# A change to a kernel

A Trainium2 kernel in Tile for eight cores. Each change is traced through the code before it is run; then its result is given, and at the end why.

## The inputs

From the reference program:

~~~python
kernel_name = 'mk_decoder_postln_d1_seqx_r4_a57417'
~~~

The reference program's inputs, by name, type and shape, before any split over the cores:

~~~text
x: bfloat16 [16, 256, 256]
ctx_1024: bfloat16 [16, 77, 256]
L0_attn_w_qkv: bfloat16 [768, 256]
L0_attn_w_out: bfloat16 [256, 256]
L0_attn_b_out: bfloat16 [256]
L0_xattn_Wq: bfloat16 [256, 256]
L0_xattn_bq: bfloat16 [256]
L0_xattn_Wk: bfloat16 [256, 256]
L0_xattn_bk: bfloat16 [256]
L0_xattn_Wv: bfloat16 [256, 256]
L0_xattn_bv: bfloat16 [256]
L0_ffn_ln1_weight: bfloat16 [256]
L0_ffn_ln1_bias: bfloat16 [256]
L0_ffn_ln2_weight: bfloat16 [256]
L0_ffn_ln2_bias: bfloat16 [256]
L0_ffn_qkv_weight: bfloat16 [384, 256]
L0_ffn_proj_weight: bfloat16 [256, 256]
L0_ffn_router_weight: bfloat16 [8, 256]
L0_ffn_moe_w1: bfloat16 [8, 256, 512]
L0_ffn_moe_w2: bfloat16 [8, 512, 256]
~~~

## The kernel

This version passes the check below.

~~~python
import numpy as np
import ml_dtypes
from concourse import mybir, bass
BF = mybir.dt.bfloat16
F32 = mybir.dt.float32
U32 = mybir.dt.uint32
AF = mybir.ActivationFunctionType
ALU = mybir.AluOpType
AX = mybir.AxisListType
EPS = 1e-5
ALL = [list(range(8))]
def input_shard_spec():
    b = ("core_a", "core_b", "hbm")
    return {"x": (b, None, None), "ctx_1024": (b, None, None)}
def _constants():
    p = np.arange(128)
    ident = np.eye(128)
    hmask = (p[:, None] // 16 == p[None, :] // 16).astype(np.float64)
    jt = np.arange(64) // 16
    kmask = np.where(p[:, None] < 64, 0.25, 1.0) * (p[:, None] // 16 % 4 == jt[None, :])
    seq = np.array([2 * (o % 8) + o // 8 for o in range(16)])
    neg = np.zeros((128, 128))
    neg[:16, :] = np.where(seq[:, None] > seq[p % 16][None, :], -1e30, 0.0)
    hot = np.zeros((128, 512))
    hot[:16, :] = np.arange(16)[:, None] == (np.arange(512)[None, :] % 16)
    cb = np.concatenate([hmask, kmask, neg, hot], 1).astype(ml_dtypes.bfloat16)
    eps = np.tile(np.array([[EPS, EPS * EPS, 1e-6, -1.0]]), (128, 1))
    iota = np.tile(np.arange(8)[None, :], (128, 1))
    cf = np.concatenate([eps, iota], 1).astype(np.float32)
    return ident.astype(ml_dtypes.bfloat16), cb, cf
def kernel(tc, ins, outs):
    nc = tc.nc
    out = outs[0]
    V, A, T, P, SP = nc.vector, nc.scalar, nc.tensor, nc.gpsimd, nc.sync
    id_np, cb_np, cf_np = _constants()
    id_d = nc.inline_tensor(id_np, name="id_tab")
    cb_d = nc.inline_tensor(cb_np, name="cb_tab")
    cf_d = nc.inline_tensor(cf_np, name="cf_tab")
    with (
        tc.sbuf_pool(name="sb", bufs=1) as sb,
        tc.sbuf_pool(name="wk", bufs=2) as wk,
        tc.psum_pool(name="ps", bufs=1) as pp,
    ):
        def psA(name, shape, dt=F32):
            return pp.tile(shape, dt, tag="A", bufs=3, name=name)
        def psH(name, shape, dt=F32):
            return pp.tile(shape, dt, tag="H", bufs=3, name=name)
        def psY(name, shape, dt=F32):
            return pp.tile(shape, dt, tag="Y", bufs=2, name=name)
        turn = [0]
        def psB(name, shape, dt=F32):
            turn[0] += 1
            return (psY if turn[0] % 5 in (2, 4) else psH)(name, shape, dt)
        t_in = sb.tile
        ident_t = t_in([128, 128], BF, name="ident")
        x_sb = t_in([128, 2, 2, 256], BF, name="x_sb")
        wkv = t_in([128, 4, 256], BF, name="wkv")
        wqq = t_in([128, 2, 256], BF, name="wqq")
        cb = t_in([128, 832], BF, name="cb")
        cf = t_in([128, 12], F32, name="cf")
        ctx = t_in([77, 2, 256], BF, name="ctx")
        wq = t_in([128, 2, 256], BF, name="wq")
        wkk = t_in([128, 2, 256], BF, name="wkk")
        wv = t_in([128, 2, 256], BF, name="wv")
        wo = t_in([128, 2, 256], BF, name="wo")
        vec = t_in([10, 128], BF, name="vec")
        brow = t_in([1, 2, 256], BF, name="brow")
        wf = t_in([128, 3, 256], BF, name="wf")
        wp = t_in([128, 2, 256], BF, name="wp")
        wr = t_in([8, 256], BF, name="wr")
        w1 = t_in([128, 8, 2, 512], BF, name="w1")
        w2 = t_in([128, 8, 4, 256], BF, name="w2")
        def rows(k):
            return ins[k].rearrange("(t p) c -> p t c", p=128)
        A.dma_start(out=ident_t[:], in_=id_d[:, :])
        SP.dma_start(out=x_sb[:, 0], in_=ins["x"][:, 0:128, :].rearrange("s p c -> p s c"))
        A.dma_start(out=wkv[:], in_=rows("L0_attn_w_qkv")[:, 2:6])
        SP.dma_start(out=x_sb[:, 1], in_=ins["x"][:, 128:256, :].rearrange("s p c -> p s c"))
        A.dma_start(out=wqq[:], in_=rows("L0_attn_w_qkv")[:, 0:2])
        SP.dma_start(out=cf[:], in_=cf_d[:, :])
        SP.dma_start(out=cb[:], in_=cb_d[:, :])
        SP.dma_start(out=wo[:], in_=rows("L0_attn_w_out"))
        SP.dma_start(out=wkk[:], in_=rows("L0_xattn_Wk"))
        SP.dma_start(out=wq[:], in_=rows("L0_xattn_Wq"))
        SP.dma_start(out=ctx[:], in_=ins["ctx_1024"].rearrange("s k c -> k s c"))
        P.dma_start(out=brow[:, 0, :], in_=ins["L0_attn_b_out"].rearrange("(o c) -> o c", o=1))
        for i, k in enumerate(["L0_xattn_bq", "L0_ffn_ln1_weight", "L0_ffn_ln1_bias", "L0_ffn_ln2_weight", "L0_ffn_ln2_bias"]):
            P.dma_start(out=vec[2 * i:2 * i + 2, :], in_=ins[k].rearrange("(t p) -> t p", p=128))
        P.dma_start(out=brow[:, 1, :], in_=ins["L0_xattn_bv"].rearrange("(o c) -> o c", o=1))
        SP.dma_start(out=wv[:], in_=rows("L0_xattn_Wv"))
        SP.dma_start(out=wf[:], in_=rows("L0_ffn_qkv_weight"))
        SP.dma_start(out=wp[:], in_=rows("L0_ffn_proj_weight"))
        SP.dma_start(out=wr[:], in_=ins["L0_ffn_router_weight"][:, :])
        for e in range(0, 8, 2):
            SP.dma_start(out=w1[:, e:e + 2], in_=ins["L0_ffn_moe_w1"][e:e + 2].rearrange("e (t p) f -> p e t f", p=128))
            SP.dma_start(out=w2[:, e:e + 2], in_=ins["L0_ffn_moe_w2"][e:e + 2].rearrange("e (t p) c -> p e t c", p=128))
        ident = ident_t[:]
        hmask = cb[:, 0:128]
        kmask = cb[:, 128:192]
        negm = cb[0:16, 192:320]
        hot = cb[0:16, 320:832]
        eps1 = cf[:, 0:1]
        eps2 = cf[:, 1:2]
        eps6 = cf[:, 2:3]
        neg1 = cf[:, 3:4]
        iota8 = cf[:, 4:12]
        A.preload_act_table_set("natural_log_exp_and_others")
        wz = t_in([128, 256], BF, name="wz")
        V.memset(wz[:], 0.5)
        onest = t_in([128, 512], BF, name="onest")
        V.memset(onest[:], 1.0)
        ones = onest[0:1, 0:128]
        mhalf = t_in([128, 8], F32, name="mhalf")
        P.memset(mhalf[:], -0.5)
        ebase = t_in([128, 8], F32, name="ebase")
        P.memset(ebase[:], float(np.e))
        identf_t = t_in([128, 128], F32, name="identf")
        P.tensor_copy(identf_t[:], ident)
        identf = identf_t[:]
        pw = psA("pw", [128, 256])
        for i in range(14):
            T.matmul(pw[:], wz[:, 0:128], wz[:], start=True, stop=True)
        nr = [t_in([128, 2, 256], BF, name=f"nr{h}") for h in range(2)]
        xr = [t_in([128, 2, 256], F32, name=f"xr{h}") for h in range(2)]
        every = [[t_in([128, 8, 256], BF, name=f"every{h}{s}") for s in range(2)] for h in range(2)]
        ev = [0]
        def evac(o, i):
            ev[0] ^= 1
            if ev[0]:
                V.tensor_copy(o, i)
            else:
                A.copy(o, i)
        with tc.collective(
            replica_groups=ALL,
            shared_outs=[t[:] for t in (*nr, *xr, *every[0], *every[1])],
            sems=9,
        ) as cc:
            xT = t_in([128, 2, 512], BF, name="xT")
            for h in range(2):
                pt = psA("pt", [128, 2, 256], BF)
                for s in range(2):
                    for kt in range(2):
                        T.transpose(pt[:, kt, s * 128:(s + 1) * 128], x_sb[:, h, s, kt * 128:(kt + 1) * 128], ident)
                evac(xT[:, :, h * 256:(h + 1) * 256], pt[:])
            wkvT = t_in([128, 2, 512], BF, name="wkvT")
            for kt in range(2):
                pt = psB("ptw", [128, 512], BF)
                for o in range(4):
                    T.transpose(pt[:, o * 128:(o + 1) * 128], wkv[:, o, kt * 128:(kt + 1) * 128], ident)
                evac(wkvT[:, kt, :], pt[:])
            wqT = t_in([128, 2, 256], BF, name="wqT")
            pt = psB("ptw", [128, 2, 256], BF)
            for kt in range(2):
                for o in range(2):
                    T.transpose(pt[:, kt, o * 128:(o + 1) * 128], wqq[:, o, kt * 128:(kt + 1) * 128], ident)
            evac(wqT[:], pt[:])
            def elu1(dst, src):
                e = wk.tile([128, 512], BF, name="elu_e", tag="elu_e")
                A.activation(e[:], src, AF.Exp, bias=neg1)
                V.scalar_tensor_tensor(dst, e[:], 1.0, src, ALU.min, ALU.max)
            k_sb = [t_in([128, 2, 256], BF, name=f"k_sb{h}") for h in range(2)]
            v_sb = [t_in([128, 2, 256], BF, name=f"v_sb{h}") for h in range(2)]
            qT = t_in([128, 2, 512], BF, name="qT")
            for h in range(2):
                pk = psB("pk", [128, 512])
                T.matmul(pk[:], ones, onest[0:1, :], start=True, stop=False, skip_group_check=True)
                for s in range(2):
                    t = (2 * h + s) * 128
                    for kt in range(2):
                        T.matmul(pk[:, s * 256:(s + 1) * 256], xT[:, kt, t:t + 128], wkvT[:, kt, 0:256], start=False, stop=kt == 1, skip_group_check=True)
                elu1(k_sb[h][:].rearrange("p s c -> p (s c)"), pk[:])
            for h in range(2):
                pvv = psA("pvv", [128, 2, 256])
                for s in range(2):
                    t = (2 * h + s) * 128
                    for kt in range(2):
                        T.matmul(pvv[:, s, :], xT[:, kt, t:t + 128], wkvT[:, kt, 256:512], start=kt == 0, stop=kt == 1)
                evac(v_sb[h][:], pvv[:])
            for h in range(2):
                pq = psB("pq", [128, 2, 256])
                T.matmul(pq[:].rearrange("p a t -> p (a t)"), ones, onest[0:1, :], start=True, stop=False, skip_group_check=True)
                for hh in range(2):
                    for kt in range(2):
                        T.matmul(pq[:, hh, :], wqT[:, kt, hh * 128:(hh + 1) * 128], xT[:, kt, h * 256:(h + 1) * 256], start=False, stop=kt == 1, skip_group_check=True)
                elu1(qT[:, h], pq[:].rearrange("p a t -> p (a t)"))
            pks = psA("pks", [128, 4, 128])
            pkv = psA("pkv", [128, 4, 128])
            for dst, rhs in ((pks, None), (pkv, v_sb)):
                for s in range(2):
                    for hh in range(2):
                        c = slice(hh * 128, (hh + 1) * 128)
                        for h in range(2):
                            r = onest[:, 0:128] if rhs is None else rhs[h][:, s, c]
                            T.matmul(dst[:, 2 * s + hh, :], k_sb[h][:, s, c], r, start=h == 0, stop=h == 1)
            ksm = t_in([128, 4, 128], BF, name="ksm")
            kvm = t_in([128, 4, 128], BF, name="kvm")
            V.tensor_tensor(ksm[:], pks[:], hmask.unsqueeze(1).to_broadcast([128, 4, 128]), ALU.mult)
            V.tensor_tensor(kvm[:], pkv[:], hmask.unsqueeze(1).to_broadcast([128, 4, 128]), ALU.mult)
            oT = t_in([128, 2, 2, 256], BF, name="oT")
            def linear(h, ps):
                pd = ps("pd", [128, 2, 2, 128])
                pn = ps("pn", [128, 2, 2, 128])
                for i, (dst, m) in enumerate(((pd, ksm), (pn, kvm))):
                    for hh in range(2):
                        for s in range(2):
                            t = (2 * hh + s) * 128
                            T.matmul(dst[:, hh, s, :], m[:, 2 * s + hh, :], qT[:, h, t:t + 128], start=True, stop=True)
                    if i == 0:
                        yield
                yield
                z = wk.tile([128, 512], F32, name="z", tag="z")
                A.activation(z[:], pd[:].rearrange("p a s t -> p (a s t)"), AF.Ln, bias=eps6)
                A.activation(z[:], z[:], AF.Exp, scale=-1.0)
                yield
                V.tensor_tensor(oT[:, h].rearrange("p a t -> p (a t)"), pn[:].rearrange("p a s t -> p (a s t)"), z[:], ALU.mult)
            woT = t_in([128, 2, 256], BF, name="woT")
            wvT = t_in([128, 2, 256], BF, name="wvT")
            def transposed(src, dst, ps):
                pt = ps("ptw", [128, 2, 256], BF)
                for kt in range(2):
                    for o in range(2):
                        T.transpose(pt[:, kt, o * 128:(o + 1) * 128], src[:, o, kt * 128:(kt + 1) * 128], ident)
                A.copy(dst[:], pt[:])
            ctxT = t_in([128, 2, 154], BF, name="ctxT")
            vT = t_in([128, 10], F32, name="vT")
            vTb = t_in([128, 10], BF, name="vTb")
            mth = t_in([128, 2, 256], BF, name="mth")
            mtl = t_in([128, 2, 256], BF, name="mtl")
            vvh = t_in([128, 2], BF, name="vvh")
            vvl = t_in([128, 2], BF, name="vvl")
            gh = t_in([128, 2, 154], BF, name="gh")
            gl = t_in([128, 2, 154], BF, name="gl")
            vrh = t_in([1, 154], BF, name="vrh")
            vrl = t_in([1, 154], BF, name="vrl")
            def key_prep():
                transposed(wo, woT, psY)
                pt = psH("ptw", [128, 2, 2, 78], BF)
                for kt in range(2):
                    for s in range(2):
                        T.transpose(pt[:, kt, s, 0:77], ctx[:, s, kt * 128:(kt + 1) * 128], ident[0:77, 0:77])
                V.tensor_copy(ctxT[:].rearrange("p a (s k) -> p a s k", s=2), pt[:, :, :, 0:77])
                pt = psH("ptw", [128, 10], BF)
                T.transpose(pt[:], vec[:, :], ident[0:10, 0:10])
                V.tensor_copy(vTb[:], pt[:])
                V.tensor_copy(vT[:], pt[:])
                yield
                pm = psH("pm", [128, 2, 256])
                for ct in range(2):
                    for d in range(2):
                        T.matmul(pm[:, ct, :], wkk[:, d, ct * 128:(ct + 1) * 128], wq[:, d, :], start=d == 0, stop=d == 1)
                yield
                A.copy(mth[:], pm[:])
                yield
                V.tensor_tensor(mtl[:], pm[:], mth[:], ALU.subtract)
                yield
                puv = psH("puv", [128, 2])
                for ct in range(2):
                    for d in range(2):
                        T.matmul(puv[:, ct:ct + 1], wkk[:, d, ct * 128:(ct + 1) * 128], vTb[:, d:d + 1], start=d == 0, stop=d == 1)
                pg = psH("pg", [128, 2, 154])
                for ct in range(2):
                    n = 0
                    for w in (mth, mtl):
                        for c2 in range(2):
                            T.matmul(pg[:, ct, :], w[:, c2, ct * 128:(ct + 1) * 128], ctxT[:, c2, :], start=n == 0, stop=n == 3)
                            n += 1
                yield
                V.tensor_copy(vvh[:], puv[:])
                V.tensor_tensor(vvl[:], puv[:], vvh[:], ALU.subtract)
                yield
                pr = psH("pr", [1, 154])
                n = 0
                for w in (vvh, vvl):
                    for c2 in range(2):
                        T.matmul(pr[:], w[:, c2:c2 + 1], ctxT[:, c2, :], start=n == 0, stop=n == 3)
                        n += 1
                yield
                A.copy(gh[:], pg[:])
                A.copy(vrh[:], pr[:])
                yield
                V.tensor_tensor(gl[:], pg[:], gh[:], ALU.subtract)
                V.tensor_tensor(vrl[:], pr[:], vrh[:], ALU.subtract)
            warm = []
            def moments(srcs, nm, part=None):
                n = len(srcs)
                if part is not None:
                    st, mv = part
                    for i in range(n):
                        V.bn_aggr(mv[:, i, :], st[:, i, :])
                    return mv
                st = wk.tile([128, n, 6], F32, name="st" + nm, tag="st", bufs=4)
                mv = wk.tile([128, n, 2], F32, name="mv" + nm, tag="mv", bufs=6)
                for i, src in enumerate(srcs):
                    V.bn_stats(st[:, i, :], src)
                if nm == "2":
                    return st, mv
                for i in range(n):
                    V.bn_aggr(mv[:, i, :], st[:, i, :])
                return mv
            def neg_mr(mv, r, nm):
                nb = wk.tile([128, 2, 1], F32, name="nb" + nm, tag="nb", bufs=4)
                V.scalar_tensor_tensor(nb[:], mv[:, :, 0:1], -1.0, r, ALU.mult, ALU.mult)
                return nb
            x2f = t_in([128, 2, 2, 256], F32, name="x2f")
            ns = [t_in([128, 2, 256], BF, name=f"ns{h}") for h in range(2)]
            xs = [t_in([128, 2, 256], F32, name=f"xs{h}") for h in range(2)]
            vh = t_in([77, 2, 256], BF, name="vh")
            vl = t_in([77, 2, 256], BF, name="vl")
            def value_prep():
                transposed(wv, wvT, psH)
                yield
                pv = psY("pv", [77, 2, 256])
                for s in range(2):
                    for c2 in range(2):
                        T.matmul(pv[:, s, :], ctxT[:, c2, s * 77:(s + 1) * 77], wvT[:, c2, :], start=c2 == 0, stop=False)
                    T.matmul(pv[:, s, :], onest[0:1, 0:77], brow[:, 1, :], start=False, stop=True)
                yield
                A.copy(vh[:], pv[:])
                yield
                V.tensor_tensor(vl[:], pv[:], vh[:], ALU.subtract)
            def send(h):
                cc.remote_dma_broadcast_einops(nr[h][:], ns[h][:], remote_sem=cc.sems[2 * h], rearrange="R (b S) t c -> S (R b) t c")
                cc.remote_dma_broadcast_einops(xr[h][:], xs[h][:], remote_sem=cc.sems[2 * h + 1], rearrange="R (b S) t c -> S (R b) t c")
                cc.wait_inc(cc.sems[2 * h], 16, acquire=[nr[h][:]])
                cc.wait_inc(cc.sems[2 * h + 1], 16, acquire=[xr[h][:]])
            def stage2(h, ps):
                py = [ps("py", [128, 256]) for s in range(2)]
                for s in range(2):
                    T.matmul(py[s][:], ident, x_sb[:, h, s, :], start=True, stop=False)
                    T.matmul(py[s][:], ones, brow[:, 0, :], start=False, stop=False)
                for s in range(2):
                    for hh in range(2):
                        T.matmul(py[s][:], oT[:, h, hh, s * 128:(s + 1) * 128], woT[:, hh, :], start=False, stop=hh == 1)
                yield
                mv = moments([py[0][:], py[1][:]], "1")
                yield
                r = wk.tile([128, 2, 1], F32, name="r1", tag="r1")
                A.activation(r[:], mv[:, :, 1:2], AF.Ln, bias=eps1)
                A.activation(r[:], r[:], AF.Exp, scale=-0.5)
                yield
                nb = neg_mr(mv, r[:], "1")
                yield
                V.tensor_scalar(x2f[:, h, 0, :], py[0][:], mv[:, 0, 0:1], r[:, 0], ALU.subtract, ALU.mult)
                A.activation(x2f[:, h, 1, :], py[1][:], AF.Identity, bias=nb[:, 1], scale=r[:, 1])
                yield
                px = ps("px", [128, 2, 2, 128])
                for s in range(2):
                    for kt in range(2):
                        T.transpose(px[:, s, kt, :], x2f[:, h, s, kt * 128:(kt + 1) * 128], identf)
                yield
                xh = wk.tile([128, 2, 2, 128], BF, name="xh", tag="xh")
                xl = wk.tile([128, 2, 2, 128], BF, name="xl", tag="xl")
                A.copy(xh[:], px[:])
                yield
                V.tensor_tensor(xl[:], px[:], xh[:], ALU.subtract)
                yield
                pc = ps("pc", [128, 2, 80])
                for s in range(2):
                    k = slice(s * 77, (s + 1) * 77)
                    for a, g in ((xh, gh), (xh, gl)):
                        for kt in range(2):
                            T.matmul(pc[:, s, 0:77], a[:, s, kt, :], g[:, kt, k], start=g is gh and kt == 0, stop=False)
                    T.matmul(pc[:, s, 0:77], ones, vrh[:, k], start=False, stop=False)
                    T.matmul(pc[:, s, 0:77], ones, vrl[:, k], start=False, stop=False)
                    for kt in range(2):
                        T.matmul(pc[:, s, 0:77], xl[:, s, kt, :], gh[:, kt, k], start=False, stop=kt == 1)
                yield
                nmx = wk.tile([128, 2], F32, name="nmx", tag="nmx")
                V.tensor_reduce(nmx[:], pc[:, :, 0:77], AX.X, ALU.max, negate=True)
                yield
                pe = wk.tile([128, 2, 77], BF, name="pe", tag="pe")
                sm = wk.tile([128, 2], F32, name="sm", tag="sm")
                for s in range(2):
                    A.activation(pe[:, s, :], pc[:, s, 0:77], AF.Exp, bias=nmx[:, s:s + 1], accum_out=sm[:, s:s + 1])
                yield
                rs = wk.tile([128, 2], F32, name="rsm", tag="rsm")
                V.reciprocal(rs[:], sm[:])
                yield
                ppt = ps("ppt", [77, 2, 128], BF)
                for s in range(2):
                    T.transpose(ppt[:, s, :], pe[:, s, :], ident)
                yield
                pT = wk.tile([77, 2, 128], BF, name="pT", tag="pT")
                V.tensor_copy(pT[:], ppt[:])
                yield
                po = ps("po", [128, 2, 256])
                for s in range(2):
                    T.matmul(po[:, s, :], pT[:, s, :], vh[:, s, :], start=True, stop=False)
                    T.matmul(po[:, s, :], pT[:, s, :], vl[:, s, :], start=False, stop=True)
                yield
                y2 = wk.tile([128, 2, 256], F32, name="y2", tag="y2")
                for s in range(2):
                    V.scalar_tensor_tensor(y2[:, s, :], po[:, s, :], rs[:, s:s + 1], x2f[:, h, s, :], ALU.mult, ALU.add)
                yield
                part = moments([y2[:, 0, :], y2[:, 1, :]], "2")
                yield
                mv = moments([None, None], "2", part)
                yield
                r = wk.tile([128, 4, 1], F32, name="r2", tag="r2")
                A.activation(r[:, 0:2], mv[:, :, 1:2], AF.Ln, bias=eps1)
                A.activation(r[:, 2:4], mv[:, :, 1:2], AF.Ln, bias=eps2, scale=1.0 + EPS)
                A.activation(r[:], r[:], AF.Exp, scale=-0.5)
                yield
                for s in range(2):
                    V.tensor_scalar(ns[h][:, s, :], y2[:, s, :], mv[:, s, 0:1], r[:, 2 + s], ALU.subtract, ALU.mult)
                for s in range(2):
                    P.tensor_scalar(xs[h][:, s, :], y2[:, s, :], mv[:, s, 0:1], r[:, s], ALU.subtract, ALU.mult)
                yield
                send(h)
            wqf = t_in([128, 2, 256], BF, name="wqf")
            wkvp = t_in([128, 2, 576], BF, name="wkvp")
            wpp = t_in([128, 2, 256], BF, name="wpp")
            wpT = t_in([64, 4, 256], BF, name="wpT")
            wrT = t_in([128, 2, 8], F32, name="wrT")
            def third_prep():
                for kt in range(2):
                    pt = psY("ptw", [128, 384], BF)
                    for o in range(3):
                        T.transpose(pt[:, o * 128:(o + 1) * 128], wf[:, o, kt * 128:(kt + 1) * 128], ident)
                    for ih in range(2):
                        A.mul(
                            wqf[:, kt, ih * 128:(ih + 1) * 128].rearrange("p (i j d) -> p i j d", i=2, j=4),
                            pt[:, 0:256].rearrange("p (j ih i d) -> p ih i j d", j=4, ih=2, i=2)[:, ih],
                            0.25,
                        )
                    diag = wkvp[:, kt, :].rearrange("p (j x) -> p j x", x=144)[:, :, 0:128].rearrange("p j (a y) -> p j a y", a=2)[:, :, :, 0:16]
                    A.copy(diag, pt[:, 256:384].rearrange("p (a j d) -> p j a d", a=2, j=4))
                    if kt:
                        yield
                pt = psY("ptw", [64, 4, 256], BF)
                for i in range(4):
                    for o in range(2):
                        T.transpose(pt[:, i, o * 128:(o + 1) * 128], wpp[:, o, i * 64:(i + 1) * 64], ident)
                A.copy(wpT[:], pt[:])
                yield
                pt = psY("ptw", [128, 2, 8], BF)
                for kt in range(2):
                    T.transpose(pt[:, kt, :], wr[:, kt * 128:(kt + 1) * 128], ident[0:8, 0:8])
                V.tensor_copy(wrT[:], pt[:])
            P.memset(wkvp[:], 0.0)
            for o in range(2):
                P.tensor_copy(wpp[:, o, :].rearrange("p (i j d) -> p j i d", i=4, j=4), wp[:, o, :].rearrange("p (j i d) -> p j i d", j=4, i=4))
            l2T = [t_in([128, 2, 256], BF, name=f"l2T{h}") for h in range(2)]
            acc = [t_in([128, 2, 256], F32, name=f"acc{h}") for h in range(2)]
            gw = [t_in([128, 2, 8], F32, name=f"gw{h}") for h in range(2)]
            def pow_rstd(mv, nm):
                n = mv.shape[1]
                ve = wk.tile([128, n, 1], F32, name="ve" + nm, tag="ve" + nm)
                r = wk.tile([128, n, 1], F32, name="r" + nm, tag="r" + nm)
                V.tensor_scalar(ve[:], mv[:, :, 1:2], EPS, None, ALU.add)
                P.tensor_tensor(r[:], ve[:], mhalf[:, 0:n].unsqueeze(2), ALU.pow)
                return r
            def act_rstd(mv, nm):
                r = wk.tile([128, 1, 1], F32, name="ra" + nm, tag="ra" + nm)
                A.activation(r[:], mv[:, :, 1:2], AF.Ln, bias=eps1)
                A.activation(r[:], r[:], AF.Exp, scale=-0.5)
                return r
            def attn(h):
                p1 = psH if h else psA
                tT = wk.tile([128, 2, 256], BF, name="tT", tag="tT")
                pts = []
                for kt in range(2):
                    pt = p1("pnt", [128, 256], BF)
                    for sl in range(2):
                        T.transpose(pt[:, sl * 128:(sl + 1) * 128], nr[h][:, sl, kt * 128:(kt + 1) * 128], ident)
                    pts.append(pt)
                yield
                for kt in range(2):
                    o = tT[:, kt, :].rearrange("p (b l r) -> p l r b", b=16, l=2)
                    i = pts[kt][:].rearrange("p (l r b) -> p l r b", l=2, r=8)
                    w, b = vT[:, 2 + kt:3 + kt], vT[:, 4 + kt:5 + kt]
                    if kt or h:
                        A.activation(o, i, AF.Identity, bias=b, scale=w)
                    else:
                        V.tensor_scalar(o, i, w, b, ALU.mult, ALU.add)
                yield
                pk = [p1("pk3", [128, 2, 256]) for u in range(2)]
                pq = [psY("pq3", [128, 2, 128]) for u in range(2)]
                for u in range(2):
                    for ih in range(2):
                        for kt in range(2):
                            T.matmul(pq[u][:, ih, :], wqf[:, kt, ih * 128:(ih + 1) * 128], tT[:, kt, u * 128:(u + 1) * 128], start=kt == 0, stop=kt == 1)
                for j in range(4):
                    for kt in range(2):
                        T.matmul(pk[j // 2][:, j % 2, :], wkvp[:, kt, j * 128:(j + 1) * 128], tT[:, kt, :], start=kt == 0, stop=kt == 1)
                yield
                q3 = wk.tile([64, 16, 2, 2, 16], BF, name="q3", tag="q3")
                for u in range(2):
                    for il in range(2):
                        o = q3[:, 8 * u:8 * u + 8, :, il, :].rearrange("p b a s -> p a b s")
                        i = pq[u][64 * il:64 * il + 64].rearrange("p a (b s) -> p a b s", b=8)
                        A.copy(o, i)
                yield
                kv = wk.tile([128, 16, 4, 16], BF, name="kv", tag="kv")
                for u in range(2):
                    o = kv[:, :, 2 * u:2 * u + 2, :].rearrange("p b j t -> p j b t")
                    i = pk[u][:].rearrange("p j (b t) -> p j b t", b=16)
                    if u != h:
                        A.copy(o, i)
                    else:
                        V.tensor_copy(o, i)
                yield
                pS = p1("pS", [128, 512])
                T.matmul(pS[:], negm, hot, start=True, stop=False, skip_group_check=True)
                for b in range(16):
                    lhs = q3[:, b].rearrange("p a l s -> p (a l s)")
                    pb = 64 * (b // 2 % 2)
                    cg = 64 * (b // 4 * 2 + b % 2)
                    T.matmul(pS[pb:pb + 64, cg:cg + 64], lhs, kv[0:64, b].rearrange("p j t -> p (j t)"), start=False, stop=True, skip_group_check=True)
                yield
                pV = psY("pV", [128, 8, 64], BF)
                for g in range(8):
                    T.transpose(pV[:, g, :], kv[64:128, 2 * g:2 * g + 2].rearrange("p b j t -> p (b j t)"), ident[64:128, 64:128])
                vb = wk.tile([128, 8, 64], BF, name="vb", tag="vb")
                A.copy(vb[:], pV[:])
                yield
                S3 = pS[:].rearrange("p (g t) -> p g t", t=16)
                mx = wk.tile([128, 32], F32, name="mx", tag="mx")
                V.tensor_reduce(mx[:], S3, AX.X, ALU.max)
                yield
                sd = wk.tile([128, 512], F32, name="sd", tag="sd")
                V.tensor_tensor(sd[:].rearrange("p (g t) -> p g t", t=16), S3, mx[:].unsqueeze(2).to_broadcast([128, 32, 16]), ALU.subtract)
                yield
                se = wk.tile([128, 512], BF, name="se", tag="se")
                se3 = se[:].rearrange("p (g t) -> p g t", t=16)
                A.activation(se[:], sd[:], AF.Exp)
                yield
                ssum = wk.tile([128, 32], F32, name="ssum", tag="ssum")
                V.tensor_reduce(ssum[:], se3, AX.X, ALU.add)
                V.reciprocal(ssum[:], ssum[:])
                yield
                pb3 = wk.tile([128, 512], BF, name="pb3", tag="pb3")
                V.tensor_tensor(pb3[:].rearrange("p (g t) -> p g t", t=16), se3, ssum[:].unsqueeze(2).to_broadcast([128, 32, 16]), ALU.mult)
                yield
                pT3 = wk.tile([128, 512], BF, name="pT3", tag="pT3")
                for u in range(2):
                    pP = psA("pP", [128, 256], BF)
                    for g in range(2):
                        c = (2 * u + g) * 128
                        T.transpose(pP[:, g * 128:(g + 1) * 128], pb3[:, c:c + 128], ident)
                    if u:
                        A.copy(pT3[:, 256:512], pP[:])
                    else:
                        V.tensor_copy(pT3[:, 0:256], pP[:])
                yield
                aT = wk.tile([64, 4, 16, 16], BF, name="aT", tag="aT")
                for r in range(2):
                    pO = psA("pO", [64, 8, 64])
                    rr = slice(64 * r, 64 * r + 64)
                    for g in range(8):
                        T.matmul(pO[:, g, :], vb[rr, g, :], pT3[rr, g * 64:(g + 1) * 64], start=True, stop=True)
                    src = pO[:].rearrange("p g (i s) -> p i s g", i=4)
                    dst = aT[:].rearrange("p i s (g r) -> p r i s g", r=2)[:, r]
                    if r:
                        A.copy(dst, src)
                    else:
                        V.tensor_copy(dst, src)
                yield
                mvs, rr2, n2s, l2fs, pls, hids = [], [], [], [], [], []
                pfs = [psA("pf", [128, 256]) for sl in range(2)]
                for sl in range(2):
                    for i in range(4):
                        lhs = aT[:, i, sl * 8:(sl + 1) * 8, :].rearrange("p s b -> p (s b)")
                        T.matmul(pfs[sl][:], lhs, wpT[:, i, :], start=i == 0, stop=i == 3)
                def hidden(sl):
                    hid = wk.tile([128, 256], F32, name="hid", tag="hid", bufs=3)
                    V.tensor_tensor(hid[:], pfs[sl][:], xr[h][:, sl, :], ALU.add)
                    hids.append(hid)
                def stats(sl):
                    mv = moments([hids[sl][:]], "3")
                    rr2.append(pow_rstd(mv, "3") if h or sl else act_rstd(mv, "3"))
                    P.tensor_tensor(acc[h][:, sl, :], hids[sl][:], xr[h][:, sl, :], ALU.add)
                    mvs.append(mv)
                def normed(sl):
                    n2 = wk.tile([128, 256], F32, name="n2", tag="n2")
                    V.tensor_scalar(n2[:], hids[sl][:], mvs[sl][:, 0, 0:1], rr2[sl][:, 0], ALU.subtract, ALU.mult)
                    pl = [psA("pl", [128, 128]) for kt in range(2)]
                    for kt in range(2):
                        T.transpose(pl[kt][:], n2[:, kt * 128:(kt + 1) * 128], identf)
                    return pl
                hidden(0)
                stats(0)
                yield
                hidden(1)
                yield
                for sl in range(2):
                    pl = normed(sl)
                    yield
                    c = slice(sl * 128, (sl + 1) * 128)
                    l2f = wk.tile([128, 2, 128], F32, name="l2f", tag="l2f")
                    for kt in range(2):
                        w, b = vT[:, 6 + kt:7 + kt], vT[:, 8 + kt:9 + kt]
                        if kt and (h or sl):
                            A.activation(l2T[h][:, kt, c], pl[kt][:], AF.Identity, bias=b, scale=w)
                        else:
                            V.tensor_scalar(l2T[h][:, kt, c], pl[kt][:], w, b, ALU.mult, ALU.add)
                    yield
                    if sl == 0:
                        stats(1)
                        yield
                    for kt in range(2):
                        w, b = vT[:, 6 + kt:7 + kt], vT[:, 8 + kt:9 + kt]
                        V.tensor_scalar(l2f[:, kt, :], pl[kt][:], w, b, ALU.mult, ALU.add)
                    yield
                    pr = psA("prr", [128, 8])
                    for kt in range(2):
                        T.matmul(pr[:], l2f[:, kt, :], wrT[:, kt, :], start=kt == 0, stop=kt == 1)
                    lg = wk.tile([128, 8], F32, name="lg", tag="lg")
                    V.tensor_copy(lg[:], pr[:])
                    m8 = wk.tile([128, 8], F32, name="m8", tag="m8")
                    i8 = wk.tile([128, 8], U32, name="i8", tag="i8")
                    V.max_with_indices(m8[:], i8[:], lg[:])
                    yield
                    ge = wk.tile([128, 8], F32, name="ge", tag="ge")
                    gd = wk.tile([128, 8], F32, name="gd", tag="gd")
                    gs = wk.tile([128, 1], F32, name="gs", tag="gs")
                    V.tensor_scalar(ge[:], m8[:], m8[:, 0:1], None, ALU.subtract)
                    A.activation(ge[:], ge[:], AF.Tanh, scale=0.5)
                    V.tensor_scalar(gd[:], ge[:], -1.0, 1.0, ALU.mult, ALU.add)
                    V.reciprocal(gd[:], gd[:])
                    V.scalar_tensor_tensor(ge[:], ge[:], 1.0, gd[:], ALU.add, ALU.mult)
                    V.tensor_reduce(gs[:], ge[:], AX.X, ALU.add)
                    V.reciprocal(gs[:], gs[:])
                    f2 = wk.tile([128, 2], F32, name="f2", tag="f2")
                    V.tensor_copy(f2[:], i8[:, 0:2])
                    V.tensor_scalar(ge[:, 0:2], ge[:, 0:2], gs[:], None, ALU.mult)
                    g1 = wk.tile([128, 8], F32, name="g1", tag="g1")
                    V.tensor_scalar(g1[:], iota8, f2[:, 0:1], ge[:, 0:1], ALU.is_equal, ALU.mult)
                    V.tensor_scalar(gw[h][:, sl, :], iota8, f2[:, 1:2], ge[:, 1:2], ALU.is_equal, ALU.mult)
                    V.tensor_tensor(gw[h][:, sl, :], gw[h][:, sl, :], g1[:], ALU.add)
                    yield
            def moe_up(h, sl, e):
                c = slice(sl * 128, (sl + 1) * 128)
                ph = psH("ph", [128, 4, 128])
                for ft in range(4):
                    for kt in range(2):
                        T.matmul(ph[:, ft, :], w1[:, e, kt, ft * 128:(ft + 1) * 128], l2T[h][:, kt, c], start=kt == 0, stop=kt == 1)
                hs = wk.tile([128, 4, 128], BF, name="hs", tag="hs", bufs=7)
                A.activation(hs[:], ph[:], AF.Gelu_apprx_tanh)
                return hs
            def moe_down(h, sl, e, hs, spare=False):
                py = (psH if spare else psY)("pyy", [128, 256])
                for ft in range(4):
                    T.matmul(py[:], hs[:, ft, :], w2[:, e, ft, :], start=ft == 0, stop=ft == 3)
                V.scalar_tensor_tensor(acc[h][:, sl, :], py[:], gw[h][:, sl, e:e + 1], acc[h][:, sl, :], ALU.mult, ALU.add)
            def finish(h, sl):
                fo = t_in([128, 256], BF, name=f"fo{h}{sl}")
                mv = moments([acc[h][:, sl, :]], "4")
                last = h == 1 and sl == 1
                r = act_rstd(mv, "4") if last else pow_rstd(mv, "4")
                V.tensor_scalar(fo[:], acc[h][:, sl, :], mv[:, 0, 0:1], r[:, 0], ALU.subtract, ALU.mult)
                ev_t = every[h][sl]
                k = 4 + 2 * h + sl
                view = out.rearrange("(R l) (q b r) c -> l q R b (r c)", l=2, q=2, r=8)[sl, h]
                parts = [(slice(0, 64), cc.sems[k], SP), (slice(64, 128), cc.sems[8], A)] if last else [(slice(0, 128), cc.sems[k], SP)]
                for c, sem, _ in parts:
                    cc.remote_dma_broadcast_einops(ev_t[c], fo[c], remote_sem=sem, repeat="R p c -> S p R c")
                for c, sem, eng in parts:
                    cc.wait_inc(sem, 16, acquire=[ev_t[c]])
                    eng.dma_start(out=view[c.start // 16:c.stop // 16], in_=ev_t[c].rearrange("p r c -> p (r c)"))
            def fill(n, src=None):
                for i in range(n):
                    T.matmul(warm[-1][:], wz[:, 0:128], (wz[:] if src is None else src), start=True, stop=True)
            E = mybir.EngineType
            L, G = attn(0), attn(1)
            F, S = stage2(0, psA), stage2(1, psH)
            K, W, X = key_prep(), value_prep(), third_prep()
            n0, n1 = linear(0, psA), linear(1, psY)
            def go(*gs):
                for g in gs:
                    next(g, None)
            def lead(n=1):
                go(*[L] * n)
            def lag(n=1):
                go(*[G] * n)
            units = [(h, sl, e) for h in range(2) for sl in range(2) for e in range(8)]
            with tc.manual_schedule(engines={E.PE, E.Activation, E.DVE}):
                go(K, n0, K, n0, n0)
                go(n1, n0, K)
                go(n1, W, n1)
                go(F, K, K, W)
                go(F, F, K, K)
                go(F, F, n1)
                go(K, K)
                go(F, F, W, F, W)
                go(F, S)
                go(F, F, F, F, F)
                go(S, S, S)
                go(F, F, F, F)
                go(S, F)
                go(S, S, X)
                go(F, F)
                warm.append(psH("pwf", [128, 256]))
                fill(3)
                go(L, S, L)
                go(L, S, L, L)
                go(S, S)
                go(L, L, L)
                go(S, S, S)
                go(L)
                go(S)
                go(S)
                fill(4)
                go(L)
                fill(6)
                go(X, L, L, S)
                fill(5)
                go(L, X, S, S)
                fill(3)
                go(L, S, S)
                fill(5)
                go(L)
                fill(2)
                go(L)
                fill(7)
                go(L)
                A.preload_act_table_set("gelu_apprx_tanh_and_others")
                go(G, L, G)
                live = [(units[0], moe_up(*units[0]))]
                live.append((units[1], moe_up(*units[1])))
                go(L, L)
                go(G, G)
            with tc.manual_schedule(engines={E.PE}):
                with tc.high_priority(offset=300):
                    lead(1)
                live.append((units[2], moe_up(*units[2])))
                go(G)
                with tc.high_priority(offset=300):
                    lead(2)
                live.append((units[3], moe_up(*units[3])))
                with tc.high_priority(offset=300):
                    lead(1)
                go(G)
                plan = [2, 1, 1, 2, 1, 1, 1, 1, 0, 1, 1] + [1] * 30
                def step(i, u):
                    if u is not None:
                        live.append((u, moe_up(*u)))
                        if u == units[-1]:
                            A.preload_act_table_set("natural_log_exp_and_others")
                    lead(1)
                    (h, sl, e), hs = live.pop(0)
                    moe_down(h, sl, e, hs, u is None and e in (5, 7))
                    if e == 7 and units.index((h, sl, e)) != 7:
                        finish(h, sl)
                    if (h, sl, e) == (0, 1, 5):
                        finish(0, 0)
                    if i < 11:
                        with tc.high_priority(offset=200):
                            lag(plan[i])
                    else:
                        lag(plan[i])
                for i, u in enumerate(units[4:-1]):
                    step(i, u)
            with tc.manual_schedule(engines={E.PE, E.Activation}):
                for i, u in enumerate([units[-1]] + [None] * 4):
                    step(27 + i, u)
~~~

## The check

Each version is built for the chip and then run in the instruction-level simulator with its race detector on. The run must end, and the outputs must be finite and agree with the reference within bounds. A version can fail by a data race, a semaphore race, a deadlock, NaN or inf, wrong values, a read of memory that it has not written, or a refusal by the build. The simulator fills memory that was never written with NaN and refuses most reads of bytes that still belong to an earlier tile. Tile gives a tile its slot at its first write; tiles of one tag take their slots in the order in which the code first writes them, while other ready work may be reordered; a deadlock over slots is found when the kernel is built. The race detector takes semaphore waits and drains, with what follows from them, as order. Queue order serves between TensorE's matmuls and transposes, except in the row-tile case below; on another engine it does not order a compute instruction's write after an earlier compute instruction's read, whatever the distance. It also counts as data races, when nothing orders them, two engines on one PSUM bank and 32-partition quadrant, reads included; two matmuls from different row tiles of one tiling mode into one bank and quadrant; and two Pool instructions in which different Q7 cores both read or both write the same 16 partitions, the cores being counted from each operand's start partition. A wait on an engine's compute instruction covers its earlier compute instructions. Most reads of SBUF or PSUM bytes last written under another tensor's name are refused, padding included.

## Change 1, to the kernel above

~~~diff
--- before.py
+++ after.py
@@ -701,25 +701,27 @@
                 go(S)
                 go(S)
                 fill(4)
+                go(L, S)
+                fill(6)
+                go(L, S, L, S, S)
+                go(X)
+                fill(5)
+                go(L, X)
+                fill(3)
                 go(L)
-                fill(6)
-                go(X, L, L, S)
-                fill(5)
-                go(L, X, S, S)
-                fill(3)
-                go(L, S, S)
                 fill(5)
                 go(L)
+                go(G, G)
                 fill(2)
-                go(L)
-                fill(7)
-                go(L)
+                go(L, G)
+                fill(3)
+                go(L, G)
                 A.preload_act_table_set("gelu_apprx_tanh_and_others")
-                go(G, L, G)
+                go(L, G)
                 live = [(units[0], moe_up(*units[0]))]
                 live.append((units[1], moe_up(*units[1])))
                 go(L, L)
-                go(G, G)
+                go(G)
             with tc.manual_schedule(engines={E.PE}):
                 with tc.high_priority(offset=300):
                     lead(1)
@@ -731,7 +733,7 @@
                 with tc.high_priority(offset=300):
                     lead(1)
                 go(G)
-                plan = [2, 1, 1, 2, 1, 1, 1, 1, 0, 1, 1] + [1] * 30
+                plan = [1, 1, 0, 2, 1, 1, 1, 1, 0, 1, 1] + [1] * 30
                 def step(i, u):
                     if u is not None:
                         live.append((u, moe_up(*u)))
~~~

### Trace

1. The diff, hunk by hunk.
- Hunk 1 rewrites the tail of the first `manual_schedule` block (PE, Activation, DVE). It reorders calls on `L` (`attn(0)`), `S` (`stage2(1, psH)`), `X` (`third_prep`) and `G` (`attn(1)`), and changes the fills on `pwf`. Tags touched are H, Y, A and the `wk` tags. Through `S` it also touches `ns[1]`, `xs[1]`, `nr[1]`, `xr[1]` and `cc.sems[2]`, `cc.sems[3]`.
- Hunk 2 changes the head of `plan` from `[2, 1, 1, 2, ...]` to `[1, 1, 0, 2, ...]`, which sets how many `G` segments follow each MoE step.

2. Hunk 1, `L`. Before the hunk `L` is advanced by `go(L, S, L)` (2), `go(L, S, L, L)` (5), `go(L, L, L)` (8) and `go(L)` (9). The old tail adds 1, 2, 1, 1, 1, 1, 1, 1, 2 and ends at 20. The new tail adds 1 in `go(L, S)`, 2 in `go(L, S, L, S, S)`, 1 in `go(L, X)`, 1 and 1 in the two bare `go(L)`, 1 in each of the three `L, G` calls, and 2 in `go(L, L)`. That is also 20. The `lead` calls of the next block therefore meet the same segment as before.

3. Hunk 1, `X`. One segment ran in `go(S, S, X)`. The new `go(X)` and `go(L, X)` run segments 2 and 3. Segment 2 writes `wpT`, and `T.matmul(pfs[sl][:], lhs, wpT[:, i, :], ...)` is in segment 15 of `L`. `X` segment 2 comes when `L` stands at 12, so `wpT` is written first. Segment 3 writes `wrT`, whose first use is later still.

4. Hunk 1, `G`, slots. Could the earlier `G` starve tag H, which has 3 buffers, while `pwf` is still used by `fill`?
- `go(G, G)` runs segment 1 (two `pnt` in H) and segment 2 (two Activation reads into `tT`). H then holds `pwf`, `pnt0` and `pnt1`, exactly three.
- `fill(2)` writes `pwf` only. The first `L, G` runs segment 3: two `pk3` in H, taking the slots the `pnt` tiles give up after segment 2, and two `pq3` in Y.
- Segments 4 and 5 read `pq3` and `pk3` out. `fill(3)` is the last use of `pwf`, and it precedes the `moe_up` calls that need H for `ph`.
- `L` at those points is at segments 16 to 18, whose PSUM tiles are all tag A. Its last Y tile, `pV`, was in segment 7.

No slot cycle appears in this order.

5. Hunk 1 and hunk 2, the total of `G`. The old first block ran 2 + 2 = 4 segments; the new one runs 2 + 1 + 1 + 1 + 1 = 6. The plan's first four entries fell from 6 to 4. The two later bare `go(G)` calls are unchanged. From step 3 on, `G` is level with the old code, and the shift is confined to the interval between.

6. Hunk 1, `S`. Does `stage2(1, psH)` still reach its end? Its last lines are `yield` followed by `send(h)`, with nothing after. The segments, by the work before each `yield`, are:
- 1 `py`, 2 `moments`, 3 `r1`, 4 `nb`, 5 `x2f`;
- 6 `px`, 7 `xh`, 8 `xl`, 9 `pc`, 10 `nmx`;
- 11 `pe`, 12 `rs`, 13 `ppt`, 14 `pT`, 15 `po`;
- 16 `y2`, 17 `part`, 18 `mv`, 19 `r2`, 20 `ns`/`xs`.

Segment 21 is `send(h)`. So 21 advances are needed.

The count can be tested on `F`, the same generator for half 0: `go(F, K, K, W)` 1, `go(F, F, K, K)` 3, `go(F, F, n1)` 5, `go(F, F, W, F, W)` 8, `go(F, S)` 9, five more 14, four more 18, `go(S, F)` 19, `go(F, F)` 21. The last advance is `send(0)`, just before `pwf`. The count of 21 stands.

7. `S` in the old code: `go(F, S)` 1, `go(S, S, S)` 4, `go(S, F)` 5, `go(S, S, X)` 7, `go(L, S, L)` 8, `go(L, S, L, L)` 9, `go(S, S)` 11, `go(S, S, S)` 14, `go(S)` 15, `go(S)` 16. Then `go(X, L, L, S)` 17, `go(L, X, S, S)` 19 and `go(L, S, S)` 21. The old tail held five advances.

The new tail has `go(L, S)` 17 and `go(L, S, L, S, S)` 20. No other line names `S`: the remaining calls name `X`, `L` and `G`, and the later blocks use `lead`, `lag` and `go(G)`. `S` stops at 20, after the writes of `ns[1]` and `xs[1]`, suspended at the `yield` before `send(h)`. Python does not resume it; `next(g, None)` hides exhaustion but drives nothing by itself.

8. Consequence. `send(1)` is the only code that issues `cc.remote_dma_broadcast_einops(nr[h][:], ns[h][:], ...)` and the `xr` one for h = 1, and the only one with their `wait_inc(..., acquire=[nr[h][:]])` and `acquire=[xr[h][:]]`. The program is the same on all eight cores, so no peer writes `nr[1]` or `xr[1]` either. Is there another writer? `nr` and `xr` are created by `t_in`, listed in `shared_outs`, and otherwise only read. No memset covers them.

9. First reader. `go(G, G)` runs `T.transpose(pt[...], nr[h][:, sl, kt * 128:(kt + 1) * 128], ident)` with h = 1, on bytes that nothing has written. Later `hidden` reads `xr[1]` for h = 1, with the same lack. No wait on `sems[2]` or `sems[3]` remains, so nothing hangs: the waits disappeared together with the increments. Order does not matter either, since no schedule contains a writer.

10. Could another fault come earlier? The race detector has no write to pair with these reads. The slot order of step 4 shows no cycle. Whether the builder itself objects to a tile read without a writer is not shown in the printed lines; such an objection would still be about this unwritten read. If the read is let through, its filling is NaN, which would pass through the transpose to `tT` and on to the outputs of half 1.

11. Weighing. One fault is certain on every schedule: the 21st advance of `S` is missing, so half 1 is never broadcast and `attn(1)` reads `nr[1]` unwritten. The version should fail, most likely as a read of never-written memory at the first transpose of `G`. The second reading is that it is reported as NaN downstream.

Verdict before the run: it reads memory that it has not written, or goes out of bounds (chance of passing: 3 in 100).

### Result

The version produced NaN or inf.

~~~text
concourse.bass_interp.WorkerFailure: Worker process crashed during simulation: 1 (exit code 1), 2 (exit code 1), 4 (exit code 1), 5 (exit code 1), 6 (exit code 1)
Worker 1 raised bass_rust.NonfiniteError: pnt_779 has 32768 nan elements, 100%
(The other workers' errors are in this exception's `raised`, and on stderr.)
~~~

## Trying a fix

Steps 7 to 9 found this fault. Worker 1's `pnt_779` has 32768 NaN elements, which is 128 x 256, one whole `pnt` tile: `G` transposed unwritten `nr[1]`. The repair must supply the 21st advance of `S`, ahead of `go(G, G)`.

~~~diff
--- before.py
+++ after.py
@@ -704,5 +704,5 @@
                 go(L, S)
                 fill(6)
-                go(L, S, L, S, S)
+                go(L, S, L, S, S, S)
                 go(X)
                 fill(5)
~~~

`S` now reaches 21, so `send(1)` follows the writes of `ns[1]` and `xs[1]` and precedes every read of `nr[1]` and `xr[1]`; those reads wait for 16. `L` stays at 20, and `X` and `G` are untouched. The NaN could have hidden a slot or race fault of the earlier `G`, but tag H holds `pwf` and two `pnt`, and later tiles take slots already read out. That risk looks small. Chance of passing: 93 in 100.

The patched version passed the check.

The run confirms that the missing 21st advance was the fault; the patched version was not run on a chip. The patch cures it: `send(1)` is emitted again and change 1 stays whole. "The NaN could have hidden a slot or race fault" is too wide: a deadlock over slots is found at build, which this version had passed. `go(X, S)` should serve too (not run), as it also precedes `go(G, G)`.

## Why change 1 failed

The rule is from the stated check: the simulator fills memory that was never written with NaN. A wait on a remote buffer exists only where the code declares it. Here `send(h)` holds both the broadcasts and their `wait_inc` calls, so when it is never reached both are missing, and nothing holds the reader for the data. Before the change the old tail's five advances of `S` carried it through `send(1)` before the first segment of `G`.

On a chip the harm is real (not run): half 1 of the output would be computed from whatever bytes lay in `nr[1]` and `xr[1]`, as the code shows.

The trace in hindsight. The forecast of a failure from this cause was right; the kind named in the verdict, a read of unwritten memory, was not the one reported, which was NaN. Steps 6 and 7 decided the failure, and their counts hold. The ranking in step 11, and the verdict's kind with it, proved wrong. Step 10 left open whether the builder would object to an unwritten tile, and step 11 ranked a report of an unwritten read above NaN; the result settles both: the program was built, and the NaN was reported already in `pnt`, before `tT`. No second fault was named, and the slot order that step 4 cleared also stands in the patched version, which passed.

To carry over. When a change redistributes hand-driven generator advances, count the advances of each generator against the `yield`s it passes, plus one where code follows the last `yield`, because nothing in Python reports that the last segment, here the send, was never reached.
